# A change to a kernel

A Trainium2 kernel in raw Bass. Each change is traced through the code before it is run; then its result is given, and at the end why.

## The inputs

From the reference program:

~~~python
kernel_name = 'mk_rec_standalone_d1_rec_r8_c638b6'
~~~

The reference program's inputs, by name, type and shape:

~~~text
r_idx: int32 [2048, 26]
L0_rec_fm_emb: float32 [26, 12500, 16]
L0_rec_dnn_emb: float32 [26, 12500, 16]
L0_rec_lin_w: float32 [26, 12500]
L0_rec_fm_bias: float32 []
L0_rec_W1: float32 [416, 64]
L0_rec_b1: float32 [64]
L0_rec_W2: float32 [64, 32]
L0_rec_b2: float32 [32]
L0_rec_W3: float32 [32, 1]
L0_rec_b3: float32 [1]
L0_rec_Wf: float32 [2, 1]
L0_rec_bf: float32 [1]
~~~

## The kernel

This version passes the check below.

~~~python
from contextlib import ExitStack
import concourse.bass as bass
from concourse import mybir
P = 128
F32 = mybir.dt.float32
I32 = mybir.dt.int32
U32 = mybir.dt.uint32
ALU = mybir.AluOpType
ACT = mybir.ActivationFunctionType
AX = mybir.AxisListType
def deepfm_kernel(nc, r_idx, rows_dram, fm_bias, W1, b1, W2, b2, W3, b3, Wf, bf, out, V, DIRECT):
    B, F = r_idx.shape
    ROW = rows_dram.shape[1]
    D1, D2 = W2.shape
    E = W1.shape[0] // F
    TILES = B // P
    DNN, FM, FM_LIN = slice(0, E), slice(E, 2 * E), slice(E, ROW)
    TERMS = E + 2
    assert ROW == 2 * E + 1
    S = F - DIRECT
    GROUP = 4
    GROUPS = TILES // GROUP
    TOP = 8
    HEAD = 3
    REACH = S - HEAD
    ROUND = 8
    ROUNDS = -(-GROUP * REACH // ROUND)
    OVER_TILE = 1
    STRIDE_BITS = (F * V).bit_length()
    STRIDE = 1 << STRIDE_BITS
    assert TILES % GROUP == 0 and GROUP * STRIDE <= 1 << 24
    PER = P // E
    CHUNKS = [(f, min(PER, S - f)) for f in range(0, S, PER)] + [(S, DIRECT)]
    FULL = S // PER
    REST = (S - FULL * PER) * E
    SLAB = 32
    assert len(CHUNKS) == FULL + 2 and DIRECT <= PER and S <= SLAB and GROUP * SLAB == P
    with ExitStack() as ctx:
        def sb(name, shape, dt=F32):
            return ctx.enter_context(nc.sbuf_tensor(name, shape, dt))
        def bank(name, dt=F32):
            return ctx.enter_context(nc.psum_tensor(name, [P, 512], dt))
        def sem(name):
            return ctx.enter_context(nc.semaphore(name))
        key_base = sb("key_base", [P, GROUP, F])
        tile_no = sb("tile_no", [P, GROUP])
        ident = sb("ident", [P, P])
        last_dnn = sb("last_dnn", [P, S, E])
        last_terms = sb("last_terms", [P, GROUP, TERMS])
        last_square_sink = sb("last_square_sink", [P, E])
        w1 = sb("w1", [P, len(CHUNKS), D1])
        w2 = sb("w2", [D1, D2])
        w3 = sb("w3", [D2, 1])
        b1c = sb("b1c", [D1, 1])
        b2c = sb("b2c", [D2, 1])
        scal = sb("scal", [P, 5])
        fm_bias_c, b3_c, bf_c, wf0_c, wf1_c = (scal[:, i:i + 1] for i in range(5))
        const_c = sb("const_c", [P, 2])
        idx = sb("idx", [P, TILES, F], I32)
        capped = sb("capped", [P, TILES, F])
        wrap = sb("wrap", [P, TILES, F])
        value = sb("value", [P, TILES, F])
        based = sb("based", [P, TILES, F])
        key = sb("key", [P, TILES, F])
        direct_rows = sb("direct_rows", [P, TILES + GROUP, DIRECT], U32)
        keys = sb("keys", [P, TILES + GROUP, S])
        at_last = sb("at_last", [P, TILES, SLAB])
        at_last_t = sb("at_last_t", [P, GROUPS, P])
        last_count = sb("last_count", [P, TILES])
        beyond = sb("beyond", [P, TILES])
        left = sb("left", [P, TILES])
        over_length = sb("over_length", [P, GROUPS])
        longest = sb("longest", [GROUPS, 1])
        longest_row = sb("longest_row", [1, GROUPS])
        longest_i = sb("longest_i", [1, GROUPS], I32)
        so_far = sb("so_far", [1, GROUPS])
        zeros_row = sb("zeros_row", [1, GROUPS])
        over_count = sb("over_count", [1, GROUPS + 1], I32)
        first_length = sb("first_length", [1, GROUPS])
        first_end = sb("first_end", [1, GROUPS])
        first_count = sb("first_count", [1, GROUPS], I32)
        tile_keys = sb("tile_keys", [P, GROUP, S])
        top = sb("top", [P, GROUP, TOP])
        entry_key = sb("entry_key", [P, GROUP, TOP])
        entry_row = sb("entry_row", [P, GROUP, HEAD], U32)
        direct_row = sb("direct_row", [P, GROUP, DIRECT], U32)
        packed = sb("packed", [P, GROUP, HEAD + DIRECT, ROW])
        dnn_in = sb("dnn_in", [P, GROUP, F, E])
        tile_squares = sb("tile_squares", [P, GROUP])
        square_sink = sb("square_sink", [P, HEAD + DIRECT, E])
        pool_keys = sb("pool_keys", [P, GROUP, S])
        pool_keys_next = sb("pool_keys_next", [P, GROUP, S])
        over_top = sb("over_top", [P, ROUND])
        over_key = sb("over_key", [P, ROUND])
        over_top_i = sb("over_top_i", [P, ROUND], U32)
        over_row = sb("over_row", [P, ROUND], U32)
        over_tile = sb("over_tile", [P, ROUND], U32)
        over_of = sb("over_of", [P, GROUP, ROUND])
        over_packed = sb("over_packed", [P, ROUND, ROW])
        over_split = sb("over_split", [P, GROUP, E + 1, ROUND])
        over_squares = sb("over_squares", [P, GROUP, E, ROUND])
        round_terms = sb("round_terms", [P, GROUP, TERMS])
        dnn_t = [sb(f"dnn_t{i}", [P, len(CHUNKS), P]) for i in range(2)]
        h1 = sb("h1", [D1, P])
        h2 = sb("h2", [D2, P])
        head_terms = sb("head_terms", [P, TILES, TERMS])
        all_over_terms = sb("all_over_terms", [P, TILES, TERMS])
        last_share = sb("last_share", [P, TILES, TERMS])
        fetched_terms = sb("fetched_terms", [P, TILES, TERMS])
        terms = sb("terms", [P, TILES, TERMS])
        fm_sum_sq = sb("fm_sum_sq", [P, TILES, E])
        sq_of_sum = sb("sq_of_sum", [P, TILES])
        pair_diff = sb("pair_diff", [P, TILES])
        fm_out = sb("fm_out", [P, TILES])
        fm_part = sb("fm_part", [P, TILES])
        logit = sb("logit", [P, TILES])
        y = sb("y", [P, TILES])
        match = bank("match", I32)[:, 0:GROUP * HEAD * S].rearrange("p (q j f) -> p q j f", j=HEAD, f=S)
        OVER_HALF = ROUND // 2
        over_match = [bank(f"over_match{i}", I32)[:, 0:OVER_HALF * GROUP * REACH]
                      .rearrange("p (j q f) -> p j q f", q=GROUP, f=REACH) for i in range(2)]
        dnn_tp = [bank(f"dnn_tp{i}")[:].rearrange("p (c b) -> p c b", b=P) for i in range(2)]
        mask_ps = bank("mask_ps")[:].rearrange("p (c b) -> p c b", b=P)
        hidden_ps = bank("hidden_ps")
        h1_ps, h2_ps = hidden_ps[0:D1, 0:P], hidden_ps[0:D2, P:2 * P]
        ends_ps = bank("ends_ps")
        len_ps, dnn_ps = ends_ps[:, 0:P], ends_ps[:, P:P + TILES]
        direct_tp = len_ps
        share_ps = ends_ps[:, P + TILES:P + TILES + TILES * TERMS].rearrange("p (t n) -> p t n", n=TERMS)
        waits_over = sem("waits_over")
        idx_loaded = sem("idx_loaded")
        last_loaded = sem("last_loaded")
        w1_loaded = sem("w1_loaded")
        small_loaded = sem("small_loaded")
        base_made = sem("base_made")
        ident_made = sem("ident_made")
        cleared = sem("cleared")
        key_step = sem("key_step")
        at_last_made = sem("at_last_made")
        lengths_made = sem("lengths_made")
        lengths_t = sem("lengths_t")
        longest_made = sem("longest_made")
        longest_t = sem("longest_t")
        over_known = sem("over_known")
        last_terms_made = sem("last_terms_made")
        mask_t = sem("mask_t")
        mask_t_kept = sem("mask_t_kept")
        share_made = sem("share_made")
        share_kept = sem("share_kept")
        const_step = sem("const_step")
        group_step = sem("group_step")
        list_made = sem("list_made")
        over_list_made = sem("over_list_made")
        extra_list_made = sem("extra_list_made")
        direct_made = sem("direct_made")
        head_landed = [sem(f"head_landed{q}") for q in range(GROUP)]
        direct_landed = [sem(f"direct_landed{q}") for q in range(GROUP)]
        direct_put = sem("direct_put")
        over_landed = sem("over_landed")
        over_step = sem("over_step")
        defaults_set = sem("defaults_set")
        tile_placed = sem("tile_placed")
        transposed = sem("transposed")
        direct_transposed = sem("direct_transposed")
        dnn_t_kept = sem("dnn_t_kept")
        h1_done = sem("h1_done")
        h1_kept = sem("h1_kept")
        h2_done = sem("h2_done")
        h2_kept = sem("h2_kept")
        dnn_done = sem("dnn_done")
        end_step = sem("end_step")
        logit_done = sem("logit_done")
        y_done = sem("y_done")
        stored = sem("stored")
        def wait_alone(eng, semaphore, count):
            eng.wait_ge(semaphore, count)
            eng.sem_inc(waits_over, 1)
        block = ctx.enter_context(nc.Block())
        @block.sync
        def _(sp):
            sp.dma_start(idx[:], r_idx.rearrange("(p t) f -> p t f", p=P)).then_inc(idx_loaded, 16)
            last = rows_dram[1:F * V + 1, :].rearrange("(f v) r -> f v r", v=V)[:, V - 1, :]
            sp.dma_start(last_dnn[:], last[0:S, DNN].unsqueeze(0).broadcast_to([P, S, E])).then_inc(last_loaded, 16)
            sp.wait_ge(cleared, 1)
            for q in range(GROUP):
                sp.dma_start(last_terms[q * SLAB:q * SLAB + S, q, 0:E + 1], last[0:S, FM_LIN]).then_inc(last_loaded, 16)
            sp.dma_start(w1[:, 0:FULL, :], W1[0:FULL * P, :].rearrange("(c k) n -> k c n", k=P)
                         ).then_inc(w1_loaded, 16)
            sp.dma_start(w1[0:REST, FULL, :], W1[FULL * P:S * E, :]).then_inc(w1_loaded, 16)
            sp.dma_start(w1[0:DIRECT * E, FULL + 1, :], W1[S * E:F * E, :]).then_inc(w1_loaded, 16)
            sp.wait_ge(y_done, 1)
            sp.dma_start(out.rearrange("(p t) -> p t", p=P), y[:]).then_inc(stored, 16)
            sp.wait_ge(stored, 16)
        @block.gpsimd
        def _(pool):
            for q in range(GROUP):
                nc.gpsimd.iota(key_base[:, q, 0:S], [[V, S]], base=1 + q * STRIDE, channel_multiplier=0,
                               allow_small_or_imprecise_dtypes=True).then_inc(base_made, 1)
            nc.gpsimd.iota(key_base[:, :, S:F], [[0, GROUP], [V, DIRECT]], base=1 + S * V, channel_multiplier=0,
                           allow_small_or_imprecise_dtypes=True).then_inc(base_made, 1)
            nc.gpsimd.iota(tile_no[:], [[1, GROUP]], base=0, channel_multiplier=0,
                           allow_small_or_imprecise_dtypes=True).then_inc(base_made, 1)
            nc.gpsimd.memset(ident[:], 0.0).then_inc(ident_made, 1)
            pool.wait_ge(ident_made, 1)
            nc.gpsimd.affine_select(out=ident[:], in_=ident[:], compare_op=ALU.not_equal, fill=1.0, base=0,
                                    pattern=[[-1, P]], channel_multiplier=1).then_inc(ident_made, 1)
            def fetch(rows, numbers, semaphore):
                nc.gpsimd.indirect_dma_start(out=rows, out_offset=None, in_=rows_dram,
                                             in_offset=bass.IndirectOffsetOnAxis(ap=numbers, axis=0)
                                             ).then_inc(semaphore, 16)
            def fetch_head(g, q):
                wait_alone(pool, list_made, GROUP * g + q + 1)
                for j in range(HEAD):
                    fetch(packed[:, q, j, :], entry_row[:, q, j:j + 1], head_landed[q])
            def fetch_direct(g, q):
                wait_alone(pool, direct_made, GROUP * g + q + 1)
                for i in range(DIRECT):
                    fetch(packed[:, q, HEAD + i, :], direct_row[:, q, i:i + 1], direct_landed[q])
            def fetch_round(j, n):
                with pool.If(n > j):
                    fetch(over_packed[:, j, :], over_row[:, j:j + 1], over_landed)
                    if j + 1 < ROUND:
                        fetch_round(j + 1, n)
            with pool.Fori(0, GROUPS) as g:
                for q in range(GROUP):
                    if q == OVER_TILE:
                        pool.wait_ge(over_known, 2)
                        n = pool.value_load(longest_i[0:1, bass.ds(g, 1)], min_val=0, max_val=GROUP * REACH)
                        wait_alone(pool, over_list_made, g + 1)
                        fetch_round(0, n)
                        with pool.If(n > ROUND):
                            with pool.Fori(1, ROUNDS) as r:
                                with pool.If(n > r * ROUND):
                                    pool.wait_ge(extra_list_made, 1)
                                    pool.sem_clear(extra_list_made)
                                    fetch_round(0, n - r * ROUND)
                    if q == 0:
                        fetch_direct(g, q)
                        fetch_head(g, q)
                    else:
                        fetch_head(g, q)
                        fetch_direct(g, q)
        @block.vector
        def _(dve):
            steps = [0]
            def made(ins):
                ins.then_inc(key_step, 1)
                steps[0] += 1
                dve.wait_ge(key_step, steps[0])
            def make_keys(t0, t1):
                ts, n = slice(t0, t1), (t1 - t0) // GROUP
                made(nc.vector.tensor_scalar(capped[:, ts], idx[:, ts], float(V - 1), float(-V), ALU.min, ALU.max))
                nc.vector.tensor_tensor(based[:, ts].rearrange("p (g q) f -> p g (q f)", q=GROUP),
                                        capped[:, ts].rearrange("p (g q) f -> p g (q f)", q=GROUP),
                                        key_base[:].rearrange("p q f -> p (q f)").unsqueeze(1)
                                        .broadcast_to([P, n, GROUP * F]), ALU.add)
                made(nc.vector.tensor_scalar(wrap[:, ts], capped[:, ts], 0.0, float(V), ALU.is_lt, ALU.mult))
                nc.vector.tensor_tensor(value[:, ts], capped[:, ts], wrap[:, ts], ALU.add)
                made(nc.vector.tensor_tensor(key[:, ts], based[:, ts], wrap[:, ts], ALU.add))
                if t0 == 0:
                    nc.vector.tensor_copy(direct_row[:], key[:, 0:GROUP, S:F]).then_inc(direct_made, GROUP)
                else:
                    nc.vector.tensor_copy(direct_rows[:, ts], key[:, ts, S:F]).then_inc(key_step, 1)
                    steps[0] += 1
                made(nc.vector.scalar_tensor_tensor(out=keys[:, ts], in0=value[:, ts, 0:S], scalar=float(V - 1),
                                                    in1=key[:, ts, 0:S], op0=ALU.is_lt, op1=ALU.mult))
            def take_keys(q, t):
                return nc.vector.tensor_copy(tile_keys[:, q:q + 1, :], keys[:, bass.ds(t, 1), :])
            def find_top(q):
                return nc.vector.max(top[:, q, :], tile_keys[:, q, :])
            def make_entry_row(q):
                return nc.vector.tensor_scalar(entry_row[:, q, :], top[:, q, 0:HEAD], float(-q * STRIDE), 0.0,
                                               ALU.add, ALU.max)
            def make_entry_key(q):
                return nc.vector.tensor_scalar(entry_key[:, q, 0:HEAD], top[:, q, 0:HEAD], 0.5, None, ALU.max)
            def leave(q):
                return nc.vector.match_replace(pool_keys[:, q, :], entry_key[:, q, :], tile_keys[:, q, :], 0.0)
            def match_head(q):
                return nc.vector.tensor_tensor(match[:, q], tile_keys[:, q, :].unsqueeze(1).broadcast_to([P, HEAD, S]),
                                               entry_key[:, q, 0:HEAD].unsqueeze(2).broadcast_to([P, HEAD, S]),
                                               ALU.is_equal)
            def find_over_top():
                return nc.vector.max(over_top[:], pool_keys[:, :, 0:REACH])
            def over_top_to_int():
                return nc.vector.tensor_copy(over_top_i[:], over_top[:])
            def make_over_row():
                return nc.vector.tensor_scalar(over_row[:], over_top_i[:], STRIDE - 1, None, ALU.bitwise_and)
            def make_over_key():
                return nc.vector.tensor_scalar(over_key[:], over_top[:], 0.5, None, ALU.max)
            def make_over_tile():
                return nc.vector.tensor_scalar(over_tile[:], over_top_i[:], STRIDE_BITS, None,
                                               ALU.logical_shift_right)
            def make_over_of():
                return nc.vector.tensor_tensor(over_of[:], over_tile[:].unsqueeze(1).broadcast_to([P, GROUP, ROUND]),
                                               tile_no[:].unsqueeze(2).broadcast_to([P, GROUP, ROUND]), ALU.is_equal)
            def make_list(q, t):
                made(take_keys(q, t))
                made(find_top(q))
                make_entry_row(q).then_inc(list_made, 1)
                made(make_entry_key(q))
                leave(q).then_inc(key_step, 1)
                match_head(q).then_inc(key_step, 1)
                steps[0] += 2
            def match_over(j):
                return nc.vector.tensor_tensor(over_match[j // OVER_HALF][:, j % OVER_HALF], pool_keys[:, :, 0:REACH],
                                               over_key[:, j:j + 1].unsqueeze(2).broadcast_to([P, GROUP, REACH]),
                                               ALU.is_equal)
            def did(ins):
                ins.then_inc(group_step, 1)
                steps[0] += 1
                return steps[0]
            def after(step):
                dve.wait_ge(group_step, step)
            def place(q, j):
                m = S - j
                return nc.vector.copy_predicated(
                    dnn_in[:, q, 0:m, :], match[:, q][:, j, 0:m].unsqueeze(2).broadcast_to([P, m, E]),
                    packed[:, q, j, DNN].unsqueeze(1).broadcast_to([P, m, E]))
            def sum_head(t, q):
                return nc.vector.tensor_reduce(head_terms[:, bass.ds(t, 1), 0:E + 1],
                                               packed[:, q:q + 1, :, FM_LIN].rearrange("p q j e -> p q e j"),
                                               AX.X, ALU.add)
            def sum_squares(q):
                return nc.vector.tensor_tensor_reduce(out=square_sink[:], in0=packed[:, q, :, FM],
                                                      in1=packed[:, q, :, FM], scale=1.0, scalar=0.0,
                                                      op0=ALU.mult, op1=ALU.add,
                                                      accum_out=tile_squares[:, q:q + 1])
            def renew(g, q, placed):
                wait_alone(dve, direct_put, GROUP * g + q + 1)
                if q >= OVER_TILE:
                    wait_alone(dve, tile_placed, GROUP * g + q + 1)
                after(placed)
                make_entry_row(q).then_inc(list_made, 1)
                nc.vector.tensor_copy(direct_row[:, q:q + 1, :], direct_rows[:, bass.ds(GROUP * (g + 1) + q, 1), :]
                                      ).then_inc(direct_made, 1)
                did(match_head(q))
            def tile_steps(g, q):
                t, complete = GROUP * g + q, q >= OVER_TILE
                used = steps[0]
                wait_alone(dve, defaults_set, t + 1)
                wait_alone(dve, head_landed[q], 16 * HEAD * (g + 1))
                placed = 0
                for j in range(HEAD):
                    if j:
                        after(placed)
                    if j == HEAD - 1 and complete:
                        place(q, j).then_inc(tile_placed, 1)
                    else:
                        placed = did(place(q, j))
                    if j == 0:
                        keys_taken = did(take_keys(q, t + GROUP))
                    elif j == 1:
                        after(keys_taken)
                        top_found = did(find_top(q))
                after(top_found)
                entry_keyed = did(make_entry_key(q))
                if q == OVER_TILE - 1:
                    did(match_over(0))
                if q == OVER_TILE:
                    for p in range(OVER_TILE):
                        did(leave(p))
                if q:
                    renew(g, q - 1, used)
                if complete:
                    after(entry_keyed)
                    pool_left = did(leave(q))
                if q == GROUP - 1:
                    after(pool_left)
                    over_found = did(find_over_top())
                    after(over_found)
                    over_int = did(over_top_to_int())
                    after(over_int)
                    make_over_row().then_inc(over_list_made, 1)
                    did(make_over_key())
                    over_tiled = did(make_over_tile())
                    after(over_tiled)
                    did(make_over_of())
                wait_alone(dve, direct_landed[q], 16 * DIRECT * (g + 1))
                squared = did(sum_squares(q))
                did(sum_head(t, q))
                if q == GROUP - 1:
                    after(squared)
                    did(nc.vector.tensor_copy(head_terms[:, bass.ds(GROUP * g, GROUP), E + 1], tile_squares[:]))
            def sum_round(t, m, step, adding, final):
                into = round_terms[:] if adding else all_over_terms[:, bass.ds(t, GROUP), :]
                split, squares = over_split[:, :, :, 0:m], over_squares[:, :, :, 0:m]
                dve.wait_ge(over_step, step)
                nc.vector.tensor_tensor(split, over_packed[:, 0:m, FM_LIN].rearrange("p j e -> p e j").unsqueeze(1)
                                        .broadcast_to([P, GROUP, E + 1, m]),
                                        over_of[:, :, 0:m].unsqueeze(2).broadcast_to([P, GROUP, E + 1, m]), ALU.mult
                                        ).then_inc(over_step, 1)
                dve.wait_ge(over_step, step + 1)
                nc.vector.tensor_tensor(squares, split[:, :, 0:E, :], split[:, :, 0:E, :], ALU.mult
                                        ).then_inc(over_step, 1)
                nc.vector.tensor_reduce(into[:, :, 0:E + 1], split, AX.X, ALU.add).then_inc(over_step, 1)
                dve.wait_ge(over_step, step + 3)
                last = nc.vector.tensor_reduce(into[:, :, E + 1], squares, AX.XY, ALU.add)
                if final:
                    last.then_inc(tile_placed, OVER_TILE)
                else:
                    last.then_inc(over_step, 1)
                    dve.wait_ge(over_step, step + 4)
            def place_over(j, step):
                nc.vector.copy_predicated(
                    dnn_in[:, :, 0:REACH, :],
                    over_match[j // OVER_HALF][:, j % OVER_HALF].unsqueeze(3).broadcast_to([P, GROUP, REACH, E]),
                    over_packed[:, j, DNN].unsqueeze(1).unsqueeze(1).broadcast_to([P, GROUP, REACH, E])
                ).then_inc(over_step, 1)
                if j + 1 == ROUND:
                    return step + 1
                match_over(j + 1).then_inc(over_step, 1)
                return step + 2
            def extra_rounds(g, n):
                before = dve.value_load(over_count[0:1, bass.ds(g, 1)], min_val=0, max_val=16 * TILES * REACH)
                mine = all_over_terms[:, bass.ds(GROUP * g, GROUP), :]
                with dve.Fori(1, ROUNDS) as r:
                    with dve.If(n > r * ROUND):
                        dve.sem_clear(over_step)
                        nc.vector.match_replace(pool_keys_next[:, :, 0:REACH], over_top[:],
                                                pool_keys[:, :, 0:REACH], 0.0).then_inc(over_step, 1)
                        dve.wait_ge(over_step, 1)
                        nc.vector.tensor_copy(pool_keys[:, :, 0:REACH], pool_keys_next[:, :, 0:REACH]
                                              ).then_inc(over_step, 1)
                        dve.wait_ge(over_step, 2)
                        find_over_top().then_inc(over_step, 1)
                        dve.wait_ge(over_step, 3)
                        over_top_to_int().then_inc(over_step, 1)
                        dve.wait_ge(over_step, 4)
                        make_over_row().then_inc(extra_list_made, 1)
                        make_over_key().then_inc(over_step, 1)
                        make_over_tile().then_inc(over_step, 1)
                        dve.wait_ge(over_step, 6)
                        make_over_of().then_inc(over_step, 1)
                        match_over(0).then_inc(over_step, 1)
                        with dve.If(n > r * ROUND + ROUND):
                            wait_alone(dve, over_landed, before + 16 * ROUND * (r + 1))
                        with dve.Else():
                            wait_alone(dve, over_landed, before + 16 * n)
                        dve.wait_ge(over_step, 8)
                        place_round(g, 1, n - r * ROUND, place_over(0, 8), adding=True)
                        dve.sem_clear(over_step)
                        nc.vector.tensor_tensor(mine, mine, round_terms[:], ALU.add).then_inc(over_step, 1)
                        dve.wait_ge(over_step, 1)
            def place_round(g, j, n, step, adding=False):
                if j == ROUND:
                    if adding:
                        sum_round(GROUP * g, j, step, adding, final=False)
                    else:
                        with dve.If(n > ROUND):
                            sum_round(GROUP * g, j, step, adding, final=False)
                            extra_rounds(g, n)
                            dve.sem_inc(tile_placed, OVER_TILE)
                        with dve.Else():
                            sum_round(GROUP * g, j, step, adding, final=True)
                    return
                with dve.If(n > j):
                    dve.wait_ge(over_step, step)
                    place_round(g, j + 1, n, place_over(j, step), adding)
                with dve.Else():
                    sum_round(GROUP * g, j, step, adding, final=not adding)
            def place_overflow(g, n, target):
                placed = steps[0]
                wait_alone(dve, defaults_set, GROUP * (g + 1))
                with dve.If(n > 0):
                    wait_alone(dve, over_landed, target)
                    after(placed)
                    place_round(g, 1, n, place_over(0, 0))
                with dve.Else():
                    after(placed)
                    nc.vector.memset(round_terms[:], 0.0).then_inc(over_step, 1)
                    dve.wait_ge(over_step, 1)
                    nc.vector.tensor_copy(all_over_terms[:, bass.ds(GROUP * g, GROUP), :], round_terms[:]
                                          ).then_inc(tile_placed, OVER_TILE)
            nc.vector.memset(last_terms[:], 0.0).then_inc(cleared, 1)
            nc.vector.memset(keys[:, TILES:TILES + GROUP, :], 0.0)
            nc.vector.memset(direct_rows[:, TILES:TILES + GROUP, :], 0)
            dve.wait_ge(base_made, GROUP + 2)
            dve.wait_ge(idx_loaded, 16)
            nc.vector.memset(entry_key[:], -1.0)
            make_keys(0, GROUP)
            make_list(0, 0)
            nc.vector.memset(at_last[:], 0.0).then_inc(cleared, 1)
            make_keys(GROUP, TILES)
            make_list(1, 1)
            dve.wait_ge(cleared, 2)
            nc.vector.tensor_scalar(at_last[:, :, 0:S], value[:, :, 0:S], float(V - 1), None, ALU.is_equal
                                    ).then_inc(at_last_made, 1)
            dve.wait_ge(at_last_made, 1)
            made(nc.vector.tensor_reduce(last_count[:], at_last[:], AX.X, ALU.add))
            made(nc.vector.tensor_scalar(beyond[:], last_count[:], -1.0, float(S - HEAD), ALU.mult, ALU.add))
            made(nc.vector.tensor_scalar(left[:], beyond[:], 0.0, None, ALU.max))
            nc.vector.tensor_reduce(over_length[:], left[:].rearrange("p (g q) -> p g q", q=GROUP), AX.X, ALU.add
                                    ).then_inc(lengths_made, 1)
            make_list(2, 2)
            make_list(3, 3)
            dve.wait_ge(key_step, steps[0])
            made(find_over_top())
            made(over_top_to_int())
            make_over_row().then_inc(over_list_made, 1)
            made(make_over_key())
            made(make_over_tile())
            made(make_over_of())
            dve.wait_ge(lengths_t, 1)
            nc.vector.tensor_reduce(longest[:], len_ps[0:GROUPS, :], AX.X, ALU.max).then_inc(longest_made, 1)
            nc.vector.memset(zeros_row[:], 0.0)
            nc.vector.memset(over_count[:], 0)
            dve.wait_ge(longest_t, 1)
            nc.vector.tensor_copy(longest_i[:], len_ps[0:1, 0:GROUPS]).then_inc(over_known, 1)
            made(nc.vector.tensor_copy(longest_row[:], len_ps[0:1, 0:GROUPS]))
            made(nc.vector.tensor_tensor_scan(so_far[:], longest_row[:], zeros_row[:], 0.0, ALU.add, ALU.add))
            made(nc.vector.tensor_scalar(over_count[:, 1:GROUPS + 1], so_far[:], 16.0, None, ALU.mult))
            made(nc.vector.tensor_scalar(first_length[:], longest_row[:], float(ROUND), 16.0, ALU.min, ALU.mult))
            made(nc.vector.tensor_tensor(first_end[:], first_length[:], over_count[:, 0:GROUPS], ALU.add))
            nc.vector.tensor_scalar(first_count[:], first_end[:], 1.0, None, ALU.max).then_inc(over_known, 1)
            dve.wait_ge(small_loaded, 16 * 8)
            nc.vector.tensor_scalar(const_c[:, 0:1], b3_c, wf1_c, bf_c, ALU.mult, ALU.add).then_inc(const_step, 1)
            dve.wait_ge(const_step, 1)
            nc.vector.tensor_scalar(const_c[:, 1:2], fm_bias_c, wf0_c, const_c[:, 0:1], ALU.mult, ALU.add
                                    ).then_inc(const_step, 1)
            dve.wait_ge(over_known, 2)
            with dve.Fori(0, GROUPS) as g:
                steps[0] = 0
                n = dve.value_load(longest_i[0:1, bass.ds(g, 1)], min_val=0, max_val=GROUP * REACH)
                target = dve.value_load(first_count[0:1, bass.ds(g, 1)], min_val=1, max_val=16 * TILES * REACH)
                for q in range(GROUP):
                    if q == OVER_TILE:
                        place_overflow(g, n, target)
                    tile_steps(g, q)
                renew(g, GROUP - 1, steps[0])
                after(steps[0])
                dve.sem_clear(over_step)
                dve.sem_clear(group_step)
            def ended(n, ins):
                ins.then_inc(end_step, 1)
                dve.wait_ge(end_step, n)
            dve.wait_ge(share_kept, 1)
            ended(1, nc.vector.tensor_tensor(fetched_terms[:], all_over_terms[:], last_share[:], ALU.add))
            ended(2, nc.vector.tensor_tensor(terms[:], fetched_terms[:], head_terms[:], ALU.add))
            ended(3, nc.vector.tensor_tensor(fm_sum_sq[:], terms[:, :, 0:E], terms[:, :, 0:E], ALU.mult))
            ended(4, nc.vector.tensor_reduce(sq_of_sum[:], fm_sum_sq[:], AX.X, ALU.add))
            ended(5, nc.vector.tensor_tensor(pair_diff[:], sq_of_sum[:], terms[:, :, E + 1], ALU.subtract))
            ended(6, nc.vector.scalar_tensor_tensor(out=fm_out[:], in0=pair_diff[:], scalar=0.5, in1=terms[:, :, E],
                                                    op0=ALU.mult, op1=ALU.add))
            dve.wait_ge(const_step, 2)
            ended(7, nc.vector.tensor_scalar(fm_part[:], fm_out[:], wf0_c, const_c[:, 1:2], ALU.mult, ALU.add))
            dve.wait_ge(dnn_done, TILES)
            nc.vector.scalar_tensor_tensor(out=logit[:], in0=dnn_ps, scalar=wf1_c, in1=fm_part[:],
                                           op0=ALU.mult, op1=ALU.add).then_inc(logit_done, 1)
        @block.tensor
        def _(pe):
            pe.wait_ge(ident_made, 2)
            pe.wait_ge(at_last_made, 1)
            for g in range(GROUPS):
                last = nc.tensor.transpose(mask_ps[:, g, :],
                                           at_last[:, g * GROUP:(g + 1) * GROUP, :].rearrange("p t f -> p (t f)"),
                                           ident[:])
            last.then_inc(mask_t, 1)
            pe.wait_ge(lengths_made, 1)
            nc.tensor.transpose(len_ps[0:GROUPS, :], over_length[:], ident[:]).then_inc(lengths_t, 1)
            pe.wait_ge(longest_made, 1)
            nc.tensor.transpose(len_ps[0:1, 0:GROUPS], longest[:], ident[0:GROUPS, 0:GROUPS]).then_inc(longest_t, 1)
            pe.wait_ge(over_known, 2)
            pe.wait_ge(last_terms_made, GROUP)
            pe.wait_ge(mask_t_kept, 1)
            for g in range(GROUPS):
                last = nc.tensor.matmul(share_ps[:, g * GROUP:(g + 1) * GROUP, :].rearrange("p t n -> p (t n)"),
                                        lhsT=at_last_t[:, g, :], rhs=last_terms[:].rearrange("p q n -> p (q n)"),
                                        start=True, stop=True)
            last.then_inc(share_made, 1)
            pe.wait_ge(share_kept, 1)
            pe.wait_ge(w1_loaded, 48)
            pe.wait_ge(small_loaded, 16 * 8)
            with pe.Fori(0, GROUPS) as g:
                for q in range(GROUP):
                    t, k = GROUP * g + q, q % 2
                    pe.wait_ge(tile_placed, t + 1)
                    for c, (f, n) in enumerate(CHUNKS[:-1]):
                        last = nc.tensor.transpose(dnn_tp[k][0:n * E, c, :],
                                                   dnn_in[:, q, f:f + n, :].rearrange("p f e -> p (f e)"), ident[:])
                    last.then_inc(transposed, 1)
                    wait_alone(pe, direct_put, t + 1)
                    nc.tensor.transpose(direct_tp[0:DIRECT * E, :],
                                        dnn_in[:, q, S:F, :].rearrange("p f e -> p (f e)"), ident[:]
                                        ).then_inc(direct_transposed, 1)
                    for c, (f, n) in enumerate(CHUNKS):
                        if c == 0:
                            wait_alone(pe, dnn_t_kept, 3 * t + 1)
                        elif c >= FULL:
                            wait_alone(pe, dnn_t_kept, 3 * t + 2 + c - FULL)
                        last = nc.tensor.matmul(h1_ps, lhsT=w1[0:n * E, c, :], rhs=dnn_t[k][0:n * E, c, :],
                                                start=c == 0, stop=c == len(CHUNKS) - 1)
                    last.then_inc(h1_done, 1)
                    wait_alone(pe, h1_kept, t + 1)
                    nc.tensor.matmul(h2_ps, lhsT=w2[:], rhs=h1[:], start=True, stop=True).then_inc(h2_done, 1)
                    pe.wait_ge(h2_kept, t + 1)
                    nc.tensor.matmul(dnn_ps[:, bass.ds(t, 1)], lhsT=h2[:], rhs=w3[:], start=True, stop=True
                                     ).then_inc(dnn_done, 1)
        @block.scalar
        def _(act):
            nc.scalar.preload_act_table(ACT.Sigmoid)
            act.dma_start(w2[:], W2).then_inc(small_loaded, 16)
            act.dma_start(w3[:], W3).then_inc(small_loaded, 16)
            act.dma_start(b1c[:], b1.unsqueeze(1)).then_inc(small_loaded, 16)
            act.dma_start(b2c[:], b2.unsqueeze(1)).then_inc(small_loaded, 16)
            act.dma_start(fm_bias_c, fm_bias.unsqueeze(0).broadcast_to([P, 1])).then_inc(small_loaded, 16)
            act.dma_start(b3_c, b3.unsqueeze(0).broadcast_to([P, 1])).then_inc(small_loaded, 16)
            act.dma_start(bf_c, bf.unsqueeze(0).broadcast_to([P, 1])).then_inc(small_loaded, 16)
            act.dma_start(scal[:, 3:5], Wf.rearrange("a b -> b a").broadcast_to([P, 2])).then_inc(small_loaded, 16)
            def set_defaults(q):
                nc.scalar.copy(dnn_in[:, q, 0:S, :], last_dnn[:]).then_inc(defaults_set, 1)
            act.wait_ge(last_loaded, 16 * (GROUP + 1))
            for q in range(GROUP):
                set_defaults(q)
            for q in range(GROUP):
                fields = slice(q * SLAB, q * SLAB + S)
                nc.scalar.activation(last_square_sink[fields, :], last_terms[fields, q, 0:E], ACT.Square,
                                     accum_out=last_terms[fields, q, E + 1:TERMS]).then_inc(last_terms_made, 1)
            act.wait_ge(mask_t, 1)
            nc.scalar.copy(at_last_t[:], mask_ps).then_inc(mask_t_kept, 1)
            act.wait_ge(share_made, 1)
            nc.scalar.copy(last_share[:], share_ps).then_inc(share_kept, 1)
            act.wait_ge(small_loaded, 16 * 8)
            with act.Fori(0, GROUPS) as g:
                for q in range(GROUP):
                    t, k = GROUP * g + q, q % 2
                    wait_alone(act, direct_landed[q], 16 * DIRECT * (g + 1))
                    nc.scalar.copy(dnn_in[:, q, S:F, :], packed[:, q, HEAD:HEAD + DIRECT, DNN]
                                   ).then_inc(direct_put, 1)
                    act.wait_ge(transposed, t + 1)
                    nc.scalar.copy(dnn_t[k][:, 0:FULL, :], dnn_tp[k][:, 0:FULL, :]).then_inc(dnn_t_kept, 1)
                    nc.scalar.copy(dnn_t[k][0:REST, FULL, :], dnn_tp[k][0:REST, FULL, :]).then_inc(dnn_t_kept, 1)
                    act.wait_ge(direct_transposed, t + 1)
                    nc.scalar.copy(dnn_t[k][0:DIRECT * E, FULL + 1, :], direct_tp[0:DIRECT * E, :]
                                   ).then_inc(dnn_t_kept, 1)
                    set_defaults(q)
                    act.wait_ge(h1_done, t + 1)
                    nc.scalar.activation(h1[:], h1_ps, ACT.Relu, bias=b1c[:, 0:1]).then_inc(h1_kept, 1)
                    act.wait_ge(h2_done, t + 1)
                    nc.scalar.activation(h2[:], h2_ps, ACT.Relu, bias=b2c[:, 0:1]).then_inc(h2_kept, 1)
            act.wait_ge(logit_done, 1)
            nc.scalar.activation(y[:], logit[:], ACT.Sigmoid).then_inc(y_done, 1)
DIRECT_FIELDS = (1, 20, 21, 22)
_NAMES = ["r_idx", "rows", "fm_bias", "W1", "b1", "W2", "b2", "W3", "b3", "Wf", "bf"]
def kernel(**inputs):
    import numpy as np
    import concourse.bacc as bacc
    from concourse.bass_utils import run_bass_kernel_spmd
    given = {n: np.asarray(inputs[n if n == "r_idx" else "L0_rec_" + n]) for n in _NAMES if n != "rows"}
    dnn_emb, fm_emb, lin_w = (np.asarray(inputs["L0_rec_" + n]) for n in ("dnn_emb", "fm_emb", "lin_w"))
    F, V, E = dnn_emb.shape
    order = [f for f in range(F) if f not in DIRECT_FIELDS] + list(DIRECT_FIELDS)
    dnn_emb, fm_emb, lin_w = dnn_emb[order], fm_emb[order], lin_w[order]
    given["r_idx"] = given["r_idx"][:, order]
    given["W1"] = given["W1"].reshape(F, E, -1)[order].reshape(F * E, -1)
    rows = np.zeros((1 + F * V, 2 * E + 1), dnn_emb.dtype)
    rows[1:] = np.concatenate([dnn_emb, fm_emb, lin_w[:, :, None]], axis=2).reshape(F * V, 2 * E + 1)
    given["rows"] = rows
    given["fm_bias"] = given["fm_bias"].reshape(1)
    nc = bacc.Bacc("TRN2", target_bir_lowering=False, num_devices=1)
    arrays, args = {}, []
    for name in _NAMES:
        a = np.ascontiguousarray(given[name])
        arrays[f"in_{name}"] = a
        args.append(nc.dram_tensor(f"in_{name}", a.shape, mybir.dt.from_np(a.dtype), kind="ExternalInput").ap())
    B = given["r_idx"].shape[0]
    args.append(nc.dram_tensor("out", (B,), F32, kind="ExternalOutput").ap())
    deepfm_kernel(nc, *args, V, len(DIRECT_FIELDS))
    r = run_bass_kernel_spmd(nc, [arrays], core_ids=[0])
    return r.results[0]["out"]
~~~

## The check

Each version is built for the chip and then run in the instruction-level simulator with its race detector on. The run must end, and the outputs must be finite and agree with the reference within bounds. A version can fail by a data race, a semaphore race, a deadlock, NaN or inf, wrong values, a read of memory that it has not written, or a refusal by the build. The simulator fills memory that was never written with NaN and refuses most reads of bytes that still belong to an earlier tile. The race detector takes semaphore waits and drains, with what follows from them, as order. Queue order serves between TensorE's matmuls and transposes, except in the row-tile case below; on another engine it does not order a compute instruction's write after an earlier compute instruction's read, whatever the distance. It also counts as data races, when nothing orders them, two engines on one PSUM bank and 32-partition quadrant, reads included; two matmuls from different row tiles of one tiling mode into one bank and quadrant; and two Pool instructions in which different Q7 cores both read or both write the same 16 partitions, the cores being counted from each operand's start partition. A wait on an engine's compute instruction covers its earlier compute instructions. Most reads of SBUF or PSUM bytes last written under another tensor's name are refused, padding included.

## Change 1, to the kernel above

~~~diff
--- before.py
+++ after.py
@@ -61,7 +61,6 @@
         wrap = sb("wrap", [P, TILES, F])
         value = sb("value", [P, TILES, F])
         based = sb("based", [P, TILES, F])
-        key = sb("key", [P, TILES, F])
         direct_rows = sb("direct_rows", [P, TILES + GROUP, DIRECT], U32)
         keys = sb("keys", [P, TILES + GROUP, S])
         at_last = sb("at_last", [P, TILES, SLAB])
@@ -121,8 +120,8 @@
                       .rearrange("p (j q f) -> p j q f", q=GROUP, f=REACH) for i in range(2)]
         dnn_tp = [bank(f"dnn_tp{i}")[:].rearrange("p (c b) -> p c b", b=P) for i in range(2)]
         mask_ps = bank("mask_ps")[:].rearrange("p (c b) -> p c b", b=P)
-        hidden_ps = bank("hidden_ps")
-        h1_ps, h2_ps = hidden_ps[0:D1, 0:P], hidden_ps[0:D2, P:2 * P]
+        h1_ps = bank("h1_ps")[0:D1, 0:P]
+        h2_ps = mask_ps[0:D2, 0, :]
         ends_ps = bank("ends_ps")
         len_ps, dnn_ps = ends_ps[:, 0:P], ends_ps[:, P:P + TILES]
         direct_tp = len_ps
@@ -224,7 +223,7 @@
             with pool.Fori(0, GROUPS) as g:
                 for q in range(GROUP):
                     if q == OVER_TILE:
-                        pool.wait_ge(over_known, 2)
+                        pool.wait_ge(over_known, 1)
                         n = pool.value_load(longest_i[0:1, bass.ds(g, 1)], min_val=0, max_val=GROUP * REACH)
                         wait_alone(pool, over_list_made, g + 1)
                         fetch_round(0, n)
@@ -247,23 +246,19 @@
                 ins.then_inc(key_step, 1)
                 steps[0] += 1
                 dve.wait_ge(key_step, steps[0])
-            def make_keys(t0, t1):
-                ts, n = slice(t0, t1), (t1 - t0) // GROUP
+            def make_values(ts):
                 made(nc.vector.tensor_scalar(capped[:, ts], idx[:, ts], float(V - 1), float(-V), ALU.min, ALU.max))
-                nc.vector.tensor_tensor(based[:, ts].rearrange("p (g q) f -> p g (q f)", q=GROUP),
-                                        capped[:, ts].rearrange("p (g q) f -> p g (q f)", q=GROUP),
-                                        key_base[:].rearrange("p q f -> p (q f)").unsqueeze(1)
-                                        .broadcast_to([P, n, GROUP * F]), ALU.add)
                 made(nc.vector.tensor_scalar(wrap[:, ts], capped[:, ts], 0.0, float(V), ALU.is_lt, ALU.mult))
-                nc.vector.tensor_tensor(value[:, ts], capped[:, ts], wrap[:, ts], ALU.add)
-                made(nc.vector.tensor_tensor(key[:, ts], based[:, ts], wrap[:, ts], ALU.add))
-                if t0 == 0:
-                    nc.vector.tensor_copy(direct_row[:], key[:, 0:GROUP, S:F]).then_inc(direct_made, GROUP)
-                else:
-                    nc.vector.tensor_copy(direct_rows[:, ts], key[:, ts, S:F]).then_inc(key_step, 1)
-                    steps[0] += 1
-                made(nc.vector.scalar_tensor_tensor(out=keys[:, ts], in0=value[:, ts, 0:S], scalar=float(V - 1),
-                                                    in1=key[:, ts, 0:S], op0=ALU.is_lt, op1=ALU.mult))
+                return nc.vector.tensor_tensor(value[:, ts], capped[:, ts], wrap[:, ts], ALU.add)
+            def make_based(ts, groups):
+                return nc.vector.tensor_tensor(
+                    based[:, ts].rearrange("p (g q) f -> p g (q f)", q=GROUP),
+                    value[:, ts].rearrange("p (g q) f -> p g (q f)", q=GROUP),
+                    key_base[:].rearrange("p q f -> p (q f)").unsqueeze(1).broadcast_to([P, groups, GROUP * F]),
+                    ALU.add)
+            def make_keys(ts):
+                return nc.vector.scalar_tensor_tensor(out=keys[:, ts], in0=value[:, ts, 0:S], scalar=float(V - 1),
+                                                      in1=based[:, ts, 0:S], op0=ALU.is_lt, op1=ALU.mult)
             def take_keys(q, t):
                 return nc.vector.tensor_copy(tile_keys[:, q:q + 1, :], keys[:, bass.ds(t, 1), :])
             def find_top(q):
@@ -293,14 +288,14 @@
             def make_over_of():
                 return nc.vector.tensor_tensor(over_of[:], over_tile[:].unsqueeze(1).broadcast_to([P, GROUP, ROUND]),
                                                tile_no[:].unsqueeze(2).broadcast_to([P, GROUP, ROUND]), ALU.is_equal)
-            def make_list(q, t):
-                made(take_keys(q, t))
-                made(find_top(q))
-                make_entry_row(q).then_inc(list_made, 1)
-                made(make_entry_key(q))
-                leave(q).then_inc(key_step, 1)
-                match_head(q).then_inc(key_step, 1)
-                steps[0] += 2
+            def make_lists(qs):
+                for step in (lambda q: take_keys(q, q)), find_top, make_entry_key:
+                    for q in qs:
+                        last = step(q)
+                        if q == qs[-1]:
+                            made(last)
+                for q in qs:
+                    make_entry_row(q).then_inc(list_made, 1)
             def match_over(j):
                 return nc.vector.tensor_tensor(over_match[j // OVER_HALF][:, j % OVER_HALF], pool_keys[:, :, 0:REACH],
                                                over_key[:, j:j + 1].unsqueeze(2).broadcast_to([P, GROUP, REACH]),
@@ -474,15 +469,17 @@
             nc.vector.memset(last_terms[:], 0.0).then_inc(cleared, 1)
             nc.vector.memset(keys[:, TILES:TILES + GROUP, :], 0.0)
             nc.vector.memset(direct_rows[:, TILES:TILES + GROUP, :], 0)
+            nc.vector.memset(at_last[:], 0.0)
+            made(nc.vector.memset(entry_key[:], -1.0))
             dve.wait_ge(base_made, GROUP + 2)
             dve.wait_ge(idx_loaded, 16)
-            nc.vector.memset(entry_key[:], -1.0)
-            make_keys(0, GROUP)
-            make_list(0, 0)
-            nc.vector.memset(at_last[:], 0.0).then_inc(cleared, 1)
-            make_keys(GROUP, TILES)
-            make_list(1, 1)
-            dve.wait_ge(cleared, 2)
+            first, rest = slice(0, GROUP), slice(GROUP, TILES)
+            made(make_values(first))
+            made(make_based(first, 1))
+            nc.vector.tensor_copy(direct_row[:], based[:, first, S:F]).then_inc(direct_made, GROUP)
+            made(make_keys(first))
+            make_lists([0])
+            made(make_values(rest))
             nc.vector.tensor_scalar(at_last[:, :, 0:S], value[:, :, 0:S], float(V - 1), None, ALU.is_equal
                                     ).then_inc(at_last_made, 1)
             dve.wait_ge(at_last_made, 1)
@@ -491,21 +488,29 @@
             made(nc.vector.tensor_scalar(left[:], beyond[:], 0.0, None, ALU.max))
             nc.vector.tensor_reduce(over_length[:], left[:].rearrange("p (g q) -> p g q", q=GROUP), AX.X, ALU.add
                                     ).then_inc(lengths_made, 1)
-            make_list(2, 2)
-            make_list(3, 3)
-            dve.wait_ge(key_step, steps[0])
+            make_lists(range(1, GROUP))
+            dve.wait_ge(lengths_t, 1)
+            nc.vector.tensor_reduce(longest[:], len_ps[0:GROUPS, :], AX.X, ALU.max).then_inc(longest_made, 1)
+            for q in range(GROUP):
+                last = leave(q)
+            made(last)
             made(find_over_top())
             made(over_top_to_int())
             make_over_row().then_inc(over_list_made, 1)
             made(make_over_key())
+            dve.wait_ge(longest_t, 1)
+            nc.vector.tensor_copy(longest_i[:], len_ps[0:1, 0:GROUPS]).then_inc(over_known, 1)
             made(make_over_tile())
             made(make_over_of())
-            dve.wait_ge(lengths_t, 1)
-            nc.vector.tensor_reduce(longest[:], len_ps[0:GROUPS, :], AX.X, ALU.max).then_inc(longest_made, 1)
+            for q in range(GROUP):
+                last = match_head(q)
+            made(last)
+            made(make_based(rest, GROUPS - 1))
+            nc.vector.tensor_copy(direct_rows[:, rest], based[:, rest, S:F]).then_inc(key_step, 1)
+            steps[0] += 1
+            made(make_keys(rest))
             nc.vector.memset(zeros_row[:], 0.0)
             nc.vector.memset(over_count[:], 0)
-            dve.wait_ge(longest_t, 1)
-            nc.vector.tensor_copy(longest_i[:], len_ps[0:1, 0:GROUPS]).then_inc(over_known, 1)
             made(nc.vector.tensor_copy(longest_row[:], len_ps[0:1, 0:GROUPS]))
             made(nc.vector.tensor_tensor_scan(so_far[:], longest_row[:], zeros_row[:], 0.0, ALU.add, ALU.add))
             made(nc.vector.tensor_scalar(over_count[:, 1:GROUPS + 1], so_far[:], 16.0, None, ALU.mult))
@@ -549,16 +554,16 @@
         @block.tensor
         def _(pe):
             pe.wait_ge(ident_made, 2)
+            pe.wait_ge(lengths_made, 1)
+            nc.tensor.transpose(len_ps[0:GROUPS, :], over_length[:], ident[:]).then_inc(lengths_t, 1)
+            pe.wait_ge(longest_made, 1)
+            nc.tensor.transpose(len_ps[0:1, 0:GROUPS], longest[:], ident[0:GROUPS, 0:GROUPS]).then_inc(longest_t, 1)
             pe.wait_ge(at_last_made, 1)
             for g in range(GROUPS):
                 last = nc.tensor.transpose(mask_ps[:, g, :],
                                            at_last[:, g * GROUP:(g + 1) * GROUP, :].rearrange("p t f -> p (t f)"),
                                            ident[:])
             last.then_inc(mask_t, 1)
-            pe.wait_ge(lengths_made, 1)
-            nc.tensor.transpose(len_ps[0:GROUPS, :], over_length[:], ident[:]).then_inc(lengths_t, 1)
-            pe.wait_ge(longest_made, 1)
-            nc.tensor.transpose(len_ps[0:1, 0:GROUPS], longest[:], ident[0:GROUPS, 0:GROUPS]).then_inc(longest_t, 1)
             pe.wait_ge(over_known, 2)
             pe.wait_ge(last_terms_made, GROUP)
             pe.wait_ge(mask_t_kept, 1)
@@ -570,6 +575,13 @@
             pe.wait_ge(share_kept, 1)
             pe.wait_ge(w1_loaded, 48)
             pe.wait_ge(small_loaded, 16 * 8)
+            def second_layer(t):
+                wait_alone(pe, h1_kept, t + 1)
+                nc.tensor.matmul(h2_ps, lhsT=w2[:], rhs=h1[:], start=True, stop=True).then_inc(h2_done, 1)
+            def output_layer(t):
+                pe.wait_ge(h2_kept, t + 1)
+                nc.tensor.matmul(dnn_ps[:, bass.ds(t, 1)], lhsT=h2[:], rhs=w3[:], start=True, stop=True
+                                 ).then_inc(dnn_done, 1)
             with pe.Fori(0, GROUPS) as g:
                 for q in range(GROUP):
                     t, k = GROUP * g + q, q % 2
@@ -582,6 +594,8 @@
                     nc.tensor.transpose(direct_tp[0:DIRECT * E, :],
                                         dnn_in[:, q, S:F, :].rearrange("p f e -> p (f e)"), ident[:]
                                         ).then_inc(direct_transposed, 1)
+                    if q:
+                        second_layer(t - 1)
                     for c, (f, n) in enumerate(CHUNKS):
                         if c == 0:
                             wait_alone(pe, dnn_t_kept, 3 * t + 1)
@@ -590,11 +604,11 @@
                         last = nc.tensor.matmul(h1_ps, lhsT=w1[0:n * E, c, :], rhs=dnn_t[k][0:n * E, c, :],
                                                 start=c == 0, stop=c == len(CHUNKS) - 1)
                     last.then_inc(h1_done, 1)
-                    wait_alone(pe, h1_kept, t + 1)
-                    nc.tensor.matmul(h2_ps, lhsT=w2[:], rhs=h1[:], start=True, stop=True).then_inc(h2_done, 1)
-                    pe.wait_ge(h2_kept, t + 1)
-                    nc.tensor.matmul(dnn_ps[:, bass.ds(t, 1)], lhsT=h2[:], rhs=w3[:], start=True, stop=True
-                                     ).then_inc(dnn_done, 1)
+                    if q:
+                        output_layer(t - 1)
+                    if q == GROUP - 1:
+                        second_layer(t)
+                        output_layer(t)
         @block.scalar
         def _(act):
             nc.scalar.preload_act_table(ACT.Sigmoid)
@@ -620,6 +634,9 @@
             act.wait_ge(share_made, 1)
             nc.scalar.copy(last_share[:], share_ps).then_inc(share_kept, 1)
             act.wait_ge(small_loaded, 16 * 8)
+            def second_relu(t):
+                act.wait_ge(h2_done, t + 1)
+                nc.scalar.activation(h2[:], h2_ps, ACT.Relu, bias=b2c[:, 0:1]).then_inc(h2_kept, 1)
             with act.Fori(0, GROUPS) as g:
                 for q in range(GROUP):
                     t, k = GROUP * g + q, q % 2
@@ -632,11 +649,13 @@
                     act.wait_ge(direct_transposed, t + 1)
                     nc.scalar.copy(dnn_t[k][0:DIRECT * E, FULL + 1, :], direct_tp[0:DIRECT * E, :]
                                    ).then_inc(dnn_t_kept, 1)
-                    set_defaults(q)
+                    if q:
+                        second_relu(t - 1)
                     act.wait_ge(h1_done, t + 1)
                     nc.scalar.activation(h1[:], h1_ps, ACT.Relu, bias=b1c[:, 0:1]).then_inc(h1_kept, 1)
-                    act.wait_ge(h2_done, t + 1)
-                    nc.scalar.activation(h2[:], h2_ps, ACT.Relu, bias=b2c[:, 0:1]).then_inc(h2_kept, 1)
+                    set_defaults(q)
+                    if q == GROUP - 1:
+                        second_relu(t)
             act.wait_ge(logit_done, 1)
             nc.scalar.activation(y[:], logit[:], ACT.Sigmoid).then_inc(y_done, 1)
 DIRECT_FIELDS = (1, 20, 21, 22)
~~~

### Trace

1. Hunks in the diff's order.
 - SBUF `key` is dropped.
 - `hidden_ps` becomes bank `h1_ps`; `h2_ps` becomes `mask_ps[0:D2, 0, :]`.
 - Pool waits `over_known` at 1 instead of 2.
 - `make_keys` splits into `make_values`, `make_based` and `make_keys`; `based` now adds `value`.
 - `make_list` becomes `make_lists`; `leave` and `match_head` move out.
 - The `at_last` memset moves up, with no `cleared` increment; the `entry_key` memset gains `made`.
 - The DVE setup is reordered: `longest` and `longest_i` come earlier, the remaining keys later.
 - PE does the length transposes before the mask transposes.
 - PE delays layers 2 and 3 by one tile inside a group.
 - ACT delays `second_relu` likewise and moves `set_defaults`.

2. PSUM count: `match`, `over_match0`, `over_match1`, `dnn_tp0`, `dnn_tp1`, `mask_ps`, `h1_ps`, `ends_ps` make eight banks of 2 KiB, which is all of PSUM. SBUF only shrinks.

3. Can `h2_ps` overwrite mask data that is still needed? ACT reads `mask_ps` in `nc.scalar.copy(at_last_t[:], mask_ps).then_inc(mask_t_kept, 1)`. PE passes `pe.wait_ge(mask_t_kept, 1)` before the share matmuls, long before the first `second_layer`. The bytes are overwritten by a `start=True` matmul under the same tensor name, so stale bits do not matter.

4. Is Pool's `over_known` wait at 1 met by the right increment? The first is `tensor_copy(longest_i[:], ...)`, and the second is `first_count`, after several `made` waits on later DVE work. Value 1 therefore means that `longest_i` is written. Pool reads only `longest_i` there; `over_row` has its own `wait_alone(pool, over_list_made, g + 1)`. `first_count` is read by DVE alone, after its own wait for 2.

5. Key arithmetic. The old key was `(capped + base) + wrap`; now it is `(capped + wrap) + base`. These are integers bounded by `GROUP * STRIDE <= 1 << 24`, so both are exact. `made(make_values(first))` ends `value` before `make_based`, and `made(make_based(first, 1))` ends `based` before `direct_row` and `make_keys`. The broadcast is `[P, 1, GROUP*F]`, then `[P, GROUPS-1, GROUP*F]`, which fits slices of 4 and TILES-4 tiles. No read of `key` remains.

6. Lists. `make_lists([0])` copies keys, waits, finds top, waits, makes the entry key, waits, then writes `entry_row` with `list_made` to 1. `range(1, GROUP)` runs three copies with a wait on the last, and a wait on an instruction covers the earlier ones. Then `list_made` goes 2, 3, 4 in q order, matching Pool's `GROUP * g + q + 1`. The -1 memset of `entry_key` has its own `made`, so slots 3 to 7 hold -1 and the WAW on slots 0 to 2 is ordered.

7. `cleared` now reaches only 1. Who waits for 2? The line `dve.wait_ge(cleared, 2)` is removed, and SP waits for 1, carried by the `last_terms` memset. The `at_last` memset is covered by the `made` after it, so the `is_equal` write is ordered, and the padding columns are in place for PE through `at_last_made`.

8. `is_equal` on `value[:, :, 0:S]` needs all tiles: both `made(make_values(first))` and `made(make_values(rest))` precede it.

9. Later setup. `leave` runs for q = 0..3 with `made`, then `find_over_top`, conversion, `over_row`, `over_key`. `match_head` for four tiles ends in `made`. Before the loop, `keys[:, rest]` is waited for, and this covers the `direct_rows` copy counted by `steps[0] += 1`. In the loop, `take_keys(q, t + GROUP)` at t = 0 reads tile 4, already written. Its write over `tile_keys` follows the `made` after `match_head` and `leave`, so that WAR closes.

10. Length chain: DVE `lengths_made`, PE transpose, `lengths_t`, DVE `longest`, `longest_made`, PE transpose, `longest_t`, DVE copy. Neither side waits for something behind its own wait. DVE's read of `len_ps` into `longest_row` is now later. The next PE write into `ends_ps` is the share matmul, after `over_known` 2, which comes after `made(... longest_row ...)`. The mask transposes between use another bank. ACT waits `mask_t` and blocks nobody in this chain.

11. PE and ACT loops, g = 0. q = 0: PE transposes, runs layer 1, `h1_done` = 1. ACT keeps `dnn_t`, applies relu, `h1_kept` = 1, sets defaults. q = 1: PE transposes tile 1, and `second_layer(0)` waits `h1_kept` 1, giving `h2_done` 1. ACT copies `dnn_t`, then `second_relu(0)` waits `h2_done` 1 and gives `h2_kept` 1. PE runs layer 1 of tile 1 after `dnn_t_kept` 6, then `output_layer(0)` waits `h2_kept` 1. q = 2 repeats with 2. At q = 3 PE does `output_layer(2)`, `second_layer(3)`, `output_layer(3)`; ACT does h1 relu, defaults, `second_relu(3)`. Counts end at 4, and g = 1, q = 0 starts with t = 4 and nothing pending. The last group gives `dnn_done` = TILES. No cycle appears.

12. Reuse hazards.
 - `h1_ps`: layer 1 of tile t follows `second_layer(t-1)`, whose `h1_kept` wait ends ACT's read.
 - `h1`: ACT rewrites it after `h1_done` t+1, which covers the earlier PE matmul reading it.
 - `h2_ps`: `second_layer(t)` follows `output_layer(t-1)`, which waited `h2_kept` t.
 - `h2`: `second_relu(t)` waits `h2_done` t+1, which follows PE's read in `output_layer(t-1)`.
 ACT's own WAW pairs run through the same chains.

13. Does PE writing `dnn_ps` meet ACT reading `direct_tp` in `ends_ps`? At tile t the direct copy gives `dnn_t_kept` 3t+3, waited for at chunk FULL+1, before `output_layer(t-1)`. ACT's next direct copy waits for `direct_transposed` t+2, which covers that matmul. DVE reads `dnn_ps` only after `dnn_done` TILES. All these operands start at partition 0, so no second row tile arises.

14. Moved `set_defaults(q)`: ACT has passed `transposed` t+1, so PE's read of fields 0:S is over. DVE's next use waits on `defaults_set`, reached without needing DVE's next group. `dnn_t[k]` is rewritten two tiles later, after `h1_done`.

15. Weighing: no fault found. The riskiest new access is the delayed `output_layer(t-1)` write into `ends_ps`, closed by `wait_alone(pe, dnn_t_kept, 3 * t + 2 + c - FULL)`. Next is `h2_ps` in the mask bank, closed by `mask_t_kept`. The forecast is a pass.

Verdict before the run: it passes the check (chance of passing: 88 in 100).

### Result

The version passed the check.

## Why change 1 passed

A near version failed with a data race:

~~~text
RaceCondition: Single-core race (core 0)
WRITE(longest_i) without proper synchronization with prior op READ(longest_i) which is Pool_sequencer instruction #41, but this WRITE is only synchronized with Pool_sequencer instructions through #20.
Prior Instruction I-116 :  PL TensorLoad out=[R[Pool_tmp_load_longest_i_113]] in=[dt.int32@longest_i_set:R[Pool_tmp_114][[4, 1], [1, 1]], dt.int32@longest_i_set:R[Pool_tpb_base_hi][[4, 1], [1, 1]]] 
Current Instruction I-435 : DVE TensorCopy wait:S[longest_t]>=1 out=[dt.int32@longest_i_set:[[4, 1], [1, 4]]] in=[dt.float32@ends_ps_set:[[512, 1], [1, 4]]]  update:S[over_known]++1
~~~

From that version to this one:

~~~diff
--- before.py
+++ after.py
@@ -512,6 +512,4 @@
             nc.vector.memset(zeros_row[:], 0.0)
             nc.vector.memset(over_count[:], 0)
-            dve.wait_ge(longest_t, 1)
-            nc.vector.tensor_copy(longest_i[:], len_ps[0:1, 0:GROUPS]).then_inc(over_known, 1)
             made(nc.vector.tensor_copy(longest_row[:], len_ps[0:1, 0:GROUPS]))
             made(nc.vector.tensor_tensor_scan(so_far[:], longest_row[:], zeros_row[:], 0.0, ALU.add, ALU.add))
~~~

The delicate place is Pool's lowered threshold, `pool.wait_ge(over_known, 1)`, before `value_load(longest_i[...])`. It is sound only if no DVE write to `longest_i` comes after the first `over_known` increment without a wait that orders it after Pool's read. Here one write remains, the copy after `made(make_over_key())`, and it carries that increment itself. The only other increment is on `first_count`.

The near version kept the old late copy as well, after `memset(over_count[:], 0)`. The early copy then released Pool, whose load (I-116) read `longest_i`, while the late `tensor_copy` (I-435) could rewrite it. I-435 waits only on `longest_t`, which says nothing about Pool's read. The message reports this pair: DVE was synchronized with Pool only through #20, and the read is #41.

In the kernel before the change the single copy stood late. Pool's wait for 2 passed only after both that copy and `first_count`.

The rule comes from the message and the stated check: a write needs a wait that orders it after another engine's earlier read. The spare increment would also let PE's `over_known` wait for 2 pass before DVE's `longest_row` read of `ends_ps`, a likely second hazard in the near version, not run. Removing the late copy removes both.

The trace in hindsight. The forecast was right. Step 4 decided it: it named both `over_known` increments, `longest_i` then `first_count`, so value 1 follows the only write. It did not say outright that no later write to `longest_i` exists, which is what the near version breaks. Step 10 supplies the matching closure for PE: value 2 comes after the `longest_row` read of `ends_ps`.

Recounted: eight banks; `list_made` 2, 3, 4; `dnn_t_kept` 6 at tile 1 and 3t+3 at chunk FULL+1. Step 15 placed the greatest risk in `output_layer`, whereas the near failure was at `longest_i`. The result settles, for the checker, the doubts on the shared mask bank, the delayed layers and the moved defaults; it settles nothing about the chip.

To carry over. When a write is moved earlier and a consumer's wait threshold is lowered to match, list every write of that buffer and every increment of that semaphore: a copy left at the old place both overwrites bytes already being read and lets higher thresholds pass early.
